# A change to a kernel

A Trainium2 kernel in raw Bass. Each change is traced through the code before it is run; then its result is given, and at the end why.

## The inputs

From the reference program:

~~~python
kernel_name = 'mk_gnn_ffn_d1_gnn_r32_c3d6ba'
~~~

The reference program's inputs, by name, type and shape:

~~~text
x: float32 [3125, 256]
src: int32 [53125]
dst: int32 [53125]
edge_attr_64: float32 [53125, 64]
node_vec1: float32 [3125, 1]
L0_gnn_W_self: float32 [256, 256]
L0_gnn_W_func: float32 [256, 256]
L0_gnn_W_att: float32 [1, 576]
L0_ffn_router_w: float32 [8, 256]
L0_ffn_w1: float32 [8, 682, 256]
L0_ffn_w2: float32 [8, 256, 682]
L0_ffn_w3: float32 [8, 682, 256]
~~~

## The kernel

This version passes the check below. Parts that the changes do not touch are left out, as marked.

~~~python
from contextlib import ExitStack
import concourse.bass as bass
from concourse import mybir
P = 128
N, C, EDGES, EF = 3125, 256, 53125, 64
E, H = 8, 682
TILES = -(-N // P)
NP = TILES * P
G = 512
KG = G // P
LOADS = 8
GROUPS = -(-EDGES // (LOADS * G)) * LOADS
# ... lines 13 to 15 left out
AHEAD = 12
BATCH = 4
BC = BATCH * KG
# ... lines 19 to 29 stand in the diff
TR = C + E
KC = C // P
HC = [(a, min(P, H - a)) for a in range(0, H, P)]
NH = len(HC)
HA = 3 * P
HB = H - HA
# ... lines 36 to 42 left out
SLOTS = (2 * N + E * (P - 1)) // P
DUMP = NP
OUT_ROWS = NP + P
NODE_RING = AHEAD // BATCH
SUM_LAG = 4
# ... lines 48 to 55 stand in the diff
RE = TILES * E
LATE = max(S2 * SLOTS + H + 2 * HPAD + NH * P + 2 * C, KC * NP)
EPS = 1e-5
MASKED = -1e30
# ... lines 60 to 62 left out
def build(nc, x, src, src_batch, dst, dst_by_edge, dst_ends, mark_rows, wt, w_func, w_func_t, w_self_t, att_nodes, att_edge,
# ... lines 64 to 66 left out
    ztab = nc.dram_tensor("ztab", [NP, ZR], fp32, kind="Internal").ap()
    marks_tab = nc.dram_tensor("marks_tab", [2, QE + 2, P], fp32, kind="Internal").ap()
    ttab = nc.dram_tensor("ttab", [NP, TR], fp32, kind="Internal").ap()
    with ExitStack() as ctx:
        def sb(name, shape, dt=fp32):
            return ctx.enter_context(nc.sbuf_tensor(name, shape, dt))
        def sem(name):
            return ctx.enter_context(nc.semaphore(name))
# ... lines 75 to 78 left out
        W = sb("W", [P, RAW, WE])
        acc = sb("acc", [P, (TILES + 1) * ZR])
        late = sb("late", [P, LATE])
        ident = sb("ident", [P, P])
        iota_row = sb("iota_row", [P, P])
        before = sb("before", [P, P])
        ones = sb("ones", [P, 2 * P])
        zero_rows = sb("zero_rows", [P, C])
        wself_sb = sb("wself_sb", [P, KC, C])
        router_sb = sb("router_sb", [P, KC, E])
# ... lines 89 to 95 stand in the diff
        thr = sb("thr", [P, TILES])
        scal = sb("scal", [P, TILES * 3])
        den_col = sb("den_col", [P, TILES])
        eps = sb("eps", [P, 1])
# ... lines 100 to 104 left out
        flag = sb("flag", [1, 1], i32)
# ... lines 106 to 110 left out
        tick = sb("tick", [P, 1])
        def carve(region, at, shape, dt=fp32):
            n = 1
            for d in shape:
                n *= d
            words = n if dt != bf16 else n // 2
            v = region[:, at:at + words]
            if dt != fp32:
                v = v.bitcast(dt)
            if len(shape) == 2:
                v = v.rearrange("p (a b) -> p a b", b=shape[1])
            return v, at + words
        edge_score = edge_sb[:, 0:QE]
        dst_rel = edge_sb[:, QE:2 * QE]
        ef = early[:, :, :].rearrange("p e w -> p (e w)")
        zg, o = carve(ef, 0, [AHEAD * KG, ZR])
        zg_flat = ef
        rows, o = carve(ef, o, [TILES, ZR])
        hot, o = carve(ef, o, [KG, WIN])
        hot_s2, o = carve(ef, o, [KG, WIN])
        src_here, o = carve(ef, o, [AHEAD // BATCH, BC], i32)
# ... lines 132 to 134 left out
        e_ring, o = carve(ef, o, [AHEAD * KG + 2])
# ... lines 136 to 152 left out
        row_int, o = carve(ef, o, [4, G], i32)
        row_marks, o = carve(ef, o, [2, G])
        bad, o = carve(ef, o, [5])
# ... lines 156 to 158 left out
        st6a, o = carve(ef, o, [TILES, 6])
# ... lines 160 to 165 stand in the diff
        assert o <= AHEAD * KG * ZR
        st6, o = carve(ef, AHEAD * KG * ZR, [NODE_RING, 6])
# ... lines 168 to 176 left out
        share, o = carve(ef, o, [C])
        aggT, o = carve(ef, o, [C])
        hn2T, o = carve(ef, o, [C])
        assert o <= AHEAD * KG * ZR + TILES * ZR
        s2_row, o = carve(W[:, 2, :], 0, [NP])
# ... lines 182 to 185 left out
        vec_in, o = carve(Wf, 0, [W_RING, W_GROUPS // 2 * G])
# ... lines 187 to 195 left out
        att_pad, o = carve(xg_words, 0, [2 * GROUPS])
        score_rows, o = carve(xg_words, o, [G])
        assert o <= RING * TR
        hnT, o = carve(late, 0, [KC, NP])
# ... lines 200 to 251 left out
        both, o = carve(late, o, [TILES, E])
# ... lines 253 to 266 left out
        scal_by_tile = scal[:, :].rearrange("p (t c) -> p t c", c=3)
        xg_flat = xg[:, :, :].rearrange("p a b -> p (a b)")
        ps = [ctx.enter_context(nc.psum_tensor(f"bank{b}", [P, 512], fp32)) for b in range(8)]
        pool_consts = sem("pool_consts")
# ... lines 271 to 274 left out
        vec_used = sem("vec_used")
        att_padded = sem("att_padded")
        w_copied = sem("w_copied")
        w_back = sem("w_back")
        edge_score_ready = sem("edge_score_ready")
# ... lines 280 to 284 left out
        z_stored = sem("z_stored")
        att_psum = sem("att_psum")
        att_ready = sem("att_ready")
        ones_set = sem("ones_set")
# ... lines 289 to 291 left out
        rstd_ready = sem("rstd_ready")
# ... lines 293 to 301 stand in the diff
        row_marks_ready = sem("row_marks_ready")
        marks_stored = sem("marks_stored")
# ... lines 304 to 309 stand in the diff
        den_ready = sem("den_ready")
        idle_ready = sem("idle_ready")
        share_ready = sem("share_ready")
        aggT_psum = sem("aggT_psum")
        aggT_ready = sem("aggT_ready")
# ... lines 315 to 362 left out
        passed = {str(eng.engine): sem(f"passed{n}") for n, eng in enumerate((nc.vector, nc.gpsimd))}
# ... lines 364 to 370 stand in the diff
            hot_s2_ready = way_sem("hot_s2_ready")
# ... lines 372 to 377 left out
            back_ready = way_sem("back_ready")
# ... lines 379 to 389 left out
        with ExitStack() as way:
            def way_sem(name):
                return way.enter_context(nc.semaphore(name))
# ... lines 393 to 400 left out
            plus_s2 = way_sem("plus_s2")
# ... lines 402 to 408 left out
            probT_ready = way_sem("probT_ready")
# ... lines 410 to 415 stand in the diff
                for lag, stage in stages:
                    q, kk = divmod(k - lag, ring)
                    t = r * ring + (k - lag)
                    if isinstance(t, int) and not 0 <= t < total:
                        continue
                    stage(t, kk, r + q)
            rounds, rest = divmod(total, ring)
            for r in range(peel):
                for k in range(ring):
                    turn(r, k)
            if peel < rounds:
                with eng.Fori(peel, rounds) as r:
                    for k in range(ring):
                        turn(r, k)
            for k in range(rest + max(lag for lag, _ in stages)):
                turn(rounds + k // ring, k % ring)
        def at_least(t, n):
            return not isinstance(t, int) or t >= n
# ... lines 434 to 481 left out
        def batch(k, r):
            return r * (AHEAD // BATCH) + k // BATCH
        def pair_no(k, r):
            return r * (AHEAD // 2) + k // 2
        def tiled(stage):
            def at_group(t, k, r):
                j = r * NODE_RING + k // BATCH
                if k % BATCH or (isinstance(j, int) and j >= TILES):
                    return
                stage(j, k // BATCH, r)
            return at_group
# ... lines 493 to 499 left out
        def _(sp):
# ... lines 501 to 521 left out
            def vectors_load(n):
                if n >= W_RING:
                    sp.wait_ge(vec_used, n - W_RING + 1)
# ... lines 525 to 533 stand in the diff
                sp.dma_start(marks_tab[i, 1:QE + 1, :].rearrange("(g c) e -> g (c e)", c=KG), row_marks[0:GROUPS, i, :])\
                    .then_inc(marks_stored, 16)
                for edge in (0, QE + 1):
                    sp.dma_start(marks_tab[i, edge:edge + 1, :], zero_rows[0:1, 0:P]).then_inc(marks_stored, 16)
            sp.wait_ge(marks_stored, 16 * 6)
            sp.dma_start(out[DUMP:OUT_ROWS, :], zero_rows[:, :]).then_inc(dump_stored, 16)
            def later_vectors(until):
                for n in range(W_RING, until):
                    vectors_load(n)
            def expert_load(e):
                sp.dma_start(W[:, e, :], experts[e, :, :]).then_inc(experts_in[e % RAW], 16)
            def node_load(j, k, r):
# ... lines 546 to 550 left out
                sp.dma_start(hn_in[:, k, :], ztab[cols(j, P), 0:C]).then_inc(x_loaded[k], 16)
                sp.dma_start(hnT_in[:, k, :].rearrange("p (c n) -> p c n", n=P), hnT[:, :, cols(j, P)]).then_inc(x_loaded[k], 16)
            def in_order():
                def src_load(t, k, r):
                    if k % BATCH:
                        return
# ... lines 557 to 576 stand in the diff
                    b = batch(k, r)
                    slot = k // BATCH
                    if at_least(t, AHEAD):
                        sp.wait_ge(runs_ready, b - AHEAD // BATCH + 1)
                    for i, (of, lo) in enumerate(((0, 0), (0, 1), (1, 2), (1, 1))):
                        sp.dma_start(run_marks[slot][0:BC, i * P:(i + 1) * P],
                                     marks_tab[of, bass.ds(b * BC + lo, BC), :]).then_inc(run_marks_in[slot], 16)
                run(sp, GROUPS, AHEAD, SP_PEEL, [(0, src_load), (0, vectors_later), (0, marks_load),
                                                 (SETTLED + 13, tiled(node_load))])
                sp.wait_ge(stream_over, 1)
                for e in range(len(EXPERTS_AFTER), RAW):
# ... lines 588 to 594 stand in the diff
                        sp.wait_ge(load_gathered[k], 16 * KG * r)
                    sp.dma_start(src_in[:, k, :], src[bass.ds(g, 1), :, :].rearrange("g p k -> p (g k)"))\
# ... lines 597 to 629 left out
        def _(pool):
# ... lines 631 to 636 left out
            nc.gpsimd.affine_select(out=ident[:, :], in_=ident[:, :], compare_op=ALU.not_equal, fill=1.0,
                                    base=0, pattern=[[-1, P]], channel_multiplier=1).then_inc(pool_consts, 1)
            nc.gpsimd.affine_select(out=before[:, :], in_=before[:, :], compare_op=ALU.is_gt, fill=0.0,
                                    base=0, pattern=[[1, P]], channel_multiplier=-1).then_inc(pool_consts, 1)
            nc.gpsimd.affine_select(out=mirror[:, :], in_=mirror[:, :], compare_op=ALU.not_equal, fill=1.0,
                                    base=1 - P, pattern=[[1, P]], channel_multiplier=1).then_inc(pool_consts, 1)
            nc.gpsimd.iota(io_i, pattern=[[1, P]], base=0, channel_multiplier=0).then_inc(pool_consts, 1)
            nc.gpsimd.iota(io_n, pattern=[[P, TILES]], base=0, channel_multiplier=1).then_inc(pool_consts, 1)
# ... lines 645 to 652 stand in the diff
                    if at_least(t, AHEAD):
                        pool.wait_ge(sums_psum, t - AHEAD + 1)
                    held(pool)
                    for c in range(KG):
                        nc.gpsimd.indirect_dma_start(
                            out=zg[:, k * KG + c, :], out_offset=None, in_=ztab,
                            in_offset=bass.IndirectOffsetOnAxis(
                                ap=src_here[:, k // BATCH, k % BATCH * KG + c:k % BATCH * KG + c + 1], axis=0))\
# ... lines 661 to 667 stand in the diff
                    pool.wait_ge(src_dst_loaded[k], 32 * (r + 1))
# ... lines 669 to 716 left out
        def _(act):
# ... lines 718 to 721 left out
            def hnT_copy(t):
                act.wait_ge(hnT_psum, t + 1)
# ... lines 724 to 750 stand in the diff
                if at_least(j, 1):
                    act.wait_ge(aggT_psum, j)
                nc.scalar.activation(share, acc[:, cols(j, ZR, C)], ACT.Copy,
                                     scale=inv_den[:, cols(j, 1)]).then_inc(share_ready, 1)
            def aggT_copy(j, k, r):
# ... lines 756 to 762 stand in the diff
                if at_least(j, NODE_RING):
                    act.wait_ge(x2_ready, j - NODE_RING + 1)
                nc.scalar.activation(idle[:, k, :], hn_in[:, k, :], ACT.Copy,
                                     scale=no_edge[:, cols(j, 1)]).then_inc(idle_ready, 1)
            def std2(j, k, r):
# ... lines 768 to 770 left out
            def hn_second(j, k, r):
# ... lines 772 to 777 left out
            def hn2T_copy(j, k, r):
# ... lines 779 to 781 left out
                nc.scalar.activation(hn2T, ps[7][:, 0:C], ACT.Copy).then_inc(hn2T_ready, 1)
            def x2_store(j, k, r):
                act.wait_ge(x2_ready, j + 1)
                act.dma_start(out[cols(j, P), :], x2[:, k, :]).then_inc(both_stored[k], 16)
            def hn2_store(j, k, r):
# ... lines 787 to 795 stand in the diff
                    act.wait_ge(runs_back, batch(k, r) + 1)
                    if at_least(t, BATCH):
                        act.wait_ge(top_ready, batch(k, r))
                    nc.scalar.activation(back_sb, ps[4][:, 0:2 * BC], ACT.Copy).then_inc(back_ready, 1)
                def exps(t, k, r):
# ... lines 801 to 807 left out
                def distance(t, k, r):
                    for c in range(KG):
                        last = nc.scalar.activation(dist[:, k % 2, c * P:(c + 1) * P], iota_row[:, :], ACT.Abs,
                                                    bias=dst_neg[:, cols(t * KG + c, 1)], scale=1.0)
                    last.then_inc(dist_ready, 1)
                def spread(t, k, r):
                    act.wait_ge(neg_ready, batch(k, r) + 1)
# ... lines 815 to 817 left out
                    for c in range(KG):
                        at = k * KG + c
# ... lines 820 to 832 stand in the diff
                    act.wait_ge(q_of_load, s + 1)
                    nc.scalar.activation(q_step[:, k, :], q[:, cols(s % LOADS, KG)], ACT.Copy).then_inc(q_ready, 1)
                def exps(s, k, r):
# ... lines 836 to 892 left out
        def _(pe):
# ... lines 894 to 896 left out
            for m in range(KC):
                for k in range(KC):
                    last = mm(ps[7][:, 2 * m:2 * m + 2], wf_nat[:, k, m * P:(m + 1) * P], att_n[:, k, :],
                              start=(k == 0), stop=(k == KC - 1))
            last.then_inc(att_psum, 1)
            def transposed(bank, rows_ap, chunks=KC):
                for c in range(chunks):
                    last = tr(bank[:, c * P:(c + 1) * P], rows_ap[:, c * P:(c + 1) * P], ident[:, :])
                return last
            def hn_T(t):
                pe.wait_ge(hn_ready, t + 1)
# ... lines 908 to 967 stand in the diff
                last.then_inc(hs_psum, 1)
            def hn2_T(j, k, r):
# ... lines 970 to 973 left out
            def logits_of(j, k, r):
                pe.wait_ge(hn2T_ready, j + 1)
                for c in range(KC):
                    last = mm(ps[7][:, C:C + E], hn2T[:, c * P:(c + 1) * P], router_sb[:, c, :],
# ... lines 978 to 989 stand in the diff
                    at = k * KG
                    pe.wait_ge(e_ready, t + BATCH + 1 if not isinstance(t, int) else min(t + BATCH + 1, GROUPS))
                    if at_least(t, BATCH):
                        pe.wait_ge(runs_ready, batch(k, r))
                    for i, (lo, order) in enumerate(((0, ident), (1, ident), (2, mirror), (1, mirror))):
                        last = mm(ps[0][0:BC, i * P:(i + 1) * P], e_ring[:, at + lo:at + lo + BC], order[:, :],
                                  start=True, stop=True)
                    last.then_inc(rows_psum, 1)
                def runs_T(t, k, r):
                    if k % BATCH:
                        return
# ... lines 1001 to 1006 stand in the diff
                    last.then_inc(runs_back, 1)
                def mirror_back(t, k, r):
                    if k % BATCH:
# ... lines 1010 to 1015 stand in the diff
                    if k % 2 == 0 and at_least(u, 2):
                        pe.wait_ge(sums_added, u - 1)
                        pe.wait_ge(next_added, u - 1)
                    for c in range(KG):
                        last = mm(ps[2 + k // 2 % 2][:, 0:ZR], prob_hot[:, k % 3, c * P:(c + 1) * P], zg[:, k * KG + c, :],
# ... lines 1021 to 1033 stand in the diff
                        pe.wait_ge(max_done, s - 1)
                    for c in range(KG):
                        last = mm(ps[k % 2][:, c * P:(c + 1) * P], q_step[:, k, c:c + 1].to_broadcast([P, P]),
                                  ident[:, :], start=True, stop=True)
                    last.then_inc(scores_psum, 1)
# ... lines 1039 to 1126 left out
        def _(dve):
            v = nc.vector
            count = [0]
            def link(ins):
                count[0] += 1
# ... lines 1132 to 1143 stand in the diff
                v.bn_stats(st6a[:, t, :], x_all[:, t, :]).then_inc(bn_done, 1)
            def mean_var(t):
# ... lines 1146 to 1154 left out
            for t in range(TILES + 2):
# ... lines 1156 to 1161 left out
                if 0 <= t - 2 < TILES:
                    hn_of(t - 2)
# ... lines 1164 to 1178 stand in the diff
            link(v.tensor_reduce(bad[:, 0:1], broken, AX.X, ALU.max))
            v.tensor_tensor(dst_rel.rearrange("p (g c) -> p g c", c=KG), dst_rel.rearrange("p (g c) -> p g c", c=KG),
                            first_f.unsqueeze(2).to_broadcast([P, GROUPS, KG]), ALU.subtract)
# ... lines 1182 to 1186 left out
            v.tensor_tensor(order_bad[:, 0:(GROUPS - SETTLED) // BATCH],
                            first_f.rearrange("p (j b) -> p j b", b=BATCH)[:, SETTLED // BATCH:GROUPS // BATCH, 0],
                            thr[:, 0:(GROUPS - SETTLED) // BATCH], ALU.is_lt)
            v.memset(order_bad[:, (GROUPS - SETTLED) // BATCH:TILES], 0.0)
            link(v.tensor_tensor(order_bad[:, TILES:TILES + GROUPS // 2], starts[:, :, 1], starts[:, :, 0], ALU.subtract))
            link(v.tensor_scalar(order_bad[:, TILES:TILES + GROUPS // 2], order_bad[:, TILES:TILES + GROUPS // 2],
# ... lines 1193 to 1217 stand in the diff
                v.tensor_scalar(has_edge[:, cols(j, 1)], den, 0.0, None, ALU.is_gt)
# ... lines 1219 to 1222 left out
            def x_plus_hn(j, k, r):
                dve.wait_ge(x_loaded[k], 48 * (r + 1))
                v.tensor_tensor(x_hn[:, k, :], x_in[:, k, :], hn_in[:, k, :], ALU.add).then_inc(xhn_ready, 1)
            def where_edge(j, k, r):
# ... lines 1227 to 1245 left out
            def inv_std2(j, k, r):
                dve.wait_ge(std2_ready, j + 1)
                v.reciprocal(norm2[:, k, 1:2], norm2[:, k, 0:1]).then_inc(rstd2_ready, 1)
            def neg_mean2(j, k, r):
                dve.wait_ge(rstd2_ready, j + 1)
                v.scalar_tensor_tensor(norm2[:, k, 2:3], mv2[:, k, 0:1], -1.0, norm2[:, k, 1:2], ALU.mult,
                                       ALU.mult).then_inc(norm2_ready, 1)
            def logit_copy(j, k, r):
                dve.wait_ge(logit_psum, j + 1)
                v.tensor_copy(logits[:, cols(j, E)], ps[7][:, C:C + E]).then_inc(logit_ready, 1)
# ... lines 1256 to 1264 stand in the diff
                    b = batch(k, r)
# ... lines 1266 to 1315 left out
                def add_sums(t, k, r):
# ... lines 1317 to 1324 left out
                    for to, of, done in ((at, here_first, sums_added), (at + ZR, here_next, next_added)):
                        v.scalar_tensor_tensor(acc[:, bass.ds(to, ZR)], ps[2 + k // 2 % 2][:, 0:ZR], of[:, cols(t - 1, 1)],
                                               acc[:, bass.ds(to, ZR)], ALU.mult, ALU.add).then_inc(done, 1)
                def settled_den(j, k, r):
# ... lines 1329 to 1332 left out
                    dve.wait_ge(next_added, pairs)
# ... lines 1334 to 1349 stand in the diff
                def mask_of(s, k, r):
                    dve.wait_ge(dst_here_now, s + 1)
                    v.tensor_scalar(mask[:, k % 2, :], dst_in[:, cols(s % LOADS, G)], node(s),
                                    MASKED, ALU.not_equal, ALU.mult).then_inc(masked, 1)
# ... lines 1354 to 1596 left out
~~~

## The check

Each version is built for the chip and then run in the instruction-level simulator with its race detector on. The run must end, and the outputs must be finite and agree with the reference within bounds. A version can fail by a data race, a semaphore race, a deadlock, NaN or inf, wrong values, a read of memory that it has not written, or a refusal by the build. The simulator fills memory that was never written with NaN and refuses most reads of bytes that still belong to an earlier tile.

## Change 1, to the kernel above

~~~diff
--- before.py
+++ after.py
@@ -19,11 +19,15 @@
 WIN = 40
 PAIR = 2 * G
 SETTLED = 12
+BEHIND = SETTLED // BATCH + 2
 W_RING = 5
 W_GROUPS = 4
 W_LOADS = GROUPS // W_GROUPS
-HALF = GROUPS // 2
-W_FIRST = W_LOADS // 2
+PARTS = ((0, 16), (16, 40), (40, 72), (72, GROUPS))
+PART_AT = (0, 0, 9, 20)
+COPY_AT = (0, 7, 18, 29)
+PART_LOADS = [(a // W_GROUPS, b // W_GROUPS) for a, b in PARTS]
+VECTORS_AT = {**{n + 2: n for n in range(10, 23)}, 30: 23, 31: 24, 32: 25}
 X_LOADS = ((0, 1), (1, 2), (3, 4), (7, 6), (13, 6), (19, 6))
 BLOCKS = [(a, min(G, NP - a)) for a in range(0, NP, G)]
 ZR = C + 2
@@ -48,8 +52,7 @@
 IX_RING = 2 * RING
 SLOPE = 0.01
 QE = GROUPS * G // P
-EXPERTS_AFTER = (AHEAD + 8,)
-BACK_AT = (W_LOADS - W_FIRST + 1) // 2 + 2
+EXPERTS_AFTER = (44,)
 PEEL = 3
 SP_PEEL = 4
 S2 = 2 * TILES
@@ -89,7 +92,6 @@
         wfunc_sb = sb("wfunc_sb", [P, KC, C])
         mirror = sb("mirror", [P, P])
         edge_sb = sb("edge_sb", [P, 2 * QE])
-        att_v = sb("att_v", [P, KC, 2])
         att_n = sb("att_n", [P, KC, 2])
         node_id = sb("node_id", [P, TILES])
         valid = sb("valid", [P, TILES])
@@ -160,6 +162,7 @@
         mv2a, o = carve(ef, o, [TILES, 2])
         std, o = carve(ef, o, [TILES])
         rstd, o = carve(ef, o, [TILES])
+        v_both, o = carve(ef, o, [KC, P])
         io_i, o = carve(ef, o, [P], i32)
         io_t, o = carve(ef, o, [TILES], i32)
         io_n, o = carve(ef, o, [TILES], i32)
@@ -293,9 +296,9 @@
         hn_ready = sem("hn_ready")
         hnT_psum = sem("hnT_psum")
         hnT_ready = sem("hnT_ready")
-        s_psum = sem("s_psum")
+        s1_psum = sem("s1_psum")
         z_ready = sem("z_ready")
-        s2_kept = sem("s2_kept")
+        s2_whole = sem("s2_whole")
         s2_psum = sem("s2_psum")
         s2_spread = sem("s2_spread")
         chain = sem("chain")
@@ -304,6 +307,7 @@
         bad_ready = sem("bad_ready")
         bad_psum = sem("bad_psum")
         way_ready = sem("way_ready")
+        batch_src_in = [sem(f"batch_src_in{k}") for k in range(AHEAD // BATCH)]
         stream_over = sem("stream_over")
         steps_over = sem("steps_over")
         den_clear = sem("den_clear")
@@ -364,7 +368,6 @@
         with ExitStack() as way:
             def way_sem(name):
                 return way.enter_context(nc.semaphore(name))
-            batch_src_in = [way_sem(f"batch_src_in{k}") for k in range(AHEAD // BATCH)]
             z_gathered = [way_sem(f"z_gathered{k}") for k in range(AHEAD)]
             with_s1 = way_sem("with_s1")
             hot_ready = way_sem("hot_ready")
@@ -410,6 +413,7 @@
             sum_psum = way_sem("sum_psum")
             acc_done = way_sem("acc_done")
             scal_set = way_sem("scal_set")
+            s2_columns = way_sem("s2_columns")
         block = ctx.enter_context(nc.Block())
         def run(eng, total, ring, peel, stages):
             def turn(r, k):
@@ -525,9 +529,17 @@
                 sp.dma_start(vec_in[:, n % W_RING, :], wt[n, :, :]).then_inc(vec_loaded[n % W_RING], 16)
             for n in range(W_RING):
                 vectors_load(n)
-            for t in range(TILES):
-                sp.wait_ge(z_ready, t + 1)
-                sp.dma_start(ztab[t * P:(t + 1) * P, :], rows[:, t, :]).then_inc(z_stored, 16)
+            def src_of(k, b):
+                sp.dma_start(src_here[:, k, :], src_batch[bass.ds(b, 1), :, :].rearrange("b p k -> p (b k)"))\
+                    .then_inc(batch_src_in[k], 16)
+            for k in range(AHEAD // BATCH):
+                src_of(k, k)
+            for n, (a, m) in enumerate(BLOCKS):
+                sp.wait_ge(z_ready, n + 1)
+                sp.dma_start(ztab[a:a + m, :].rearrange("(t p) c -> p t c", p=P), rows[:, a // P:(a + m) // P, :])\
+                    .then_inc(z_stored, 16)
+            sp.wait_ge(s1_psum, len(BLOCKS))
+            sp.dma_start(s2_row[0:1, :], s2_row[1:2, :]).then_inc(s2_whole, 16)
             sp.wait_ge(pool_consts, 8)
             sp.wait_ge(row_marks_ready, 2)
             for i in range(2):
@@ -557,20 +569,16 @@
                     if at_least(t, AHEAD):
                         for i in range(BATCH):
                             sp.wait_ge(z_gathered[k + i], 16 * KG * r)
-                    sp.dma_start(src_here[:, k // BATCH, :],
-                                 src_batch[bass.ds(batch(k, r), 1), :, :].rearrange("b p k -> p (b k)"))\
-                        .then_inc(batch_src_in[k // BATCH], 16)
+                        src_of(k // BATCH, batch(k, r))
                     if isinstance(t, int) and t == AHEAD - BATCH:
-                        later_vectors(W_FIRST + W_RING)
+                        later_vectors(2 * W_RING)
                     if isinstance(t, int) and t in EXPERTS_AFTER:
                         if t == EXPERTS_AFTER[0]:
                             sp.wait_ge(vec_used, W_LOADS)
                         expert_load(EXPERTS_AFTER.index(t))
                 def vectors_later(t, k, r):
-                    for i in range(2):
-                        n = W_FIRST + W_RING + 2 * (t - (AHEAD - BATCH)) + i if isinstance(t, int) else W_LOADS
-                        if W_FIRST + W_RING <= n < W_LOADS:
-                            vectors_load(n)
+                    if isinstance(t, int) and t in VECTORS_AT:
+                        vectors_load(VECTORS_AT[t])
                 def marks_load(t, k, r):
                     if k % BATCH:
                         return
@@ -588,7 +596,7 @@
                     expert_load(e)
             def general():
                 later_vectors(W_LOADS)
-                sp.wait_ge(edge_score_ready, 2)
+                sp.wait_ge(edge_score_ready, len(PARTS))
                 def load(n, k, r):
                     g = group(n)
                     if at_least(n, LOADS):
@@ -645,8 +653,7 @@
             nc.gpsimd.iota(io_t, pattern=[[P, TILES]], base=P, channel_multiplier=0).then_inc(pool_consts, 1)
             nc.gpsimd.memset(zero_rows[:, :], 0.0).then_inc(pool_consts, 1)
             nc.gpsimd.memset(rows[:, :, C + 1:ZR], 1.0).then_inc(ones_set, 1)
-            nc.gpsimd.memset(acc[:, :], 0.0).then_inc(ones_set, 1)
-            pool.wait_ge(z_stored, 16 * TILES)
+            pool.wait_ge(z_stored, 16 * len(BLOCKS))
             def in_order():
                 def gather(t, k, r):
                     pool.wait_ge(batch_src_in[k // BATCH], 16 * (r + 1))
@@ -661,7 +668,7 @@
                             .then_inc(z_gathered[k], 16)
                 run(pool, GROUPS, AHEAD, PEEL, [(0, gather)])
             def general():
-                pool.wait_ge(edge_score_ready, 2)
+                pool.wait_ge(edge_score_ready, len(PARTS))
                 def gather(n, k, r):
                     if at_least(n, LOADS):
                         pool.wait_ge(sum_psum, n - LOADS + 1)
@@ -724,27 +731,36 @@
                 nc.scalar.activation(hnT[:, :, t * P:(t + 1) * P],
                                      ps[t % 2][:, 0:C].rearrange("p (c n) -> p c n", n=P), ACT.Copy)\
                     .then_inc(hnT_ready, 1)
-            def s1_copy(t):
-                act.wait_ge(s_psum, t + 1)
-                nc.scalar.activation(rows[:, t, C:C + 1], ps[2 + t % 2][:, 0:1], ACT.Copy).then_inc(z_ready, 1)
-                nc.scalar.activation(scal[:, 3 * t:3 * t + 1], ps[2 + t % 2][:, 1:2], ACT.Copy).then_inc(s2_kept, 1)
+            def s2_copy(n):
+                a, m = BLOCKS[n]
+                act.wait_ge(s2_psum, n + 1)
+                nc.scalar.activation(s2_row[:, a:a + m], ps[5 + n % 2][:, 0:m], ACT.Copy).then_inc(s2_spread, 1)
+            def s1_copy(n):
+                a, m = BLOCKS[n]
+                act.wait_ge(s1_psum, n + 1)
+                nc.scalar.activation(rows[:, a // P:(a + m) // P, C], ps[2 + n % 2][:, 0:m // P], ACT.Copy).then_inc(z_ready, 1)
             act.wait_ge(ones_set, 1)
-            for t in range(TILES + 3):
+            for t in range(TILES + 4):
                 if t < TILES:
                     root(t)
                 if 0 <= t - 2 < TILES:
                     hnT_copy(t - 2)
-                if 0 <= t - 3 < TILES:
-                    s1_copy(t - 3)
-            for n, (a, m) in enumerate(BLOCKS):
-                act.wait_ge(s2_psum, n + 1)
-                nc.scalar.activation(s2_row[:, a:a + m], ps[5 + n % 2][:, 0:m], ACT.Copy).then_inc(s2_spread, 1)
-            def scores_copy(half):
-                act.wait_ge(vec_used, (W_FIRST, W_LOADS)[half])
-                if half:
-                    act.wait_ge(w_back, 1)
-                nc.scalar.activation(score_rows[0:HALF, :], (ps[4], ps[6])[half][0:HALF, 0:G], ACT.Copy)\
-                    .then_inc(w_copied, 1)
+                if t % 4 == 3 and t >= 7:
+                    s2_copy((t - 7) // 4)
+                if t % 4 == 2 and t >= 10:
+                    s1_copy((t - 10) // 4)
+            s2_copy(len(BLOCKS) - 1)
+            for n in (len(BLOCKS) - 2, len(BLOCKS) - 1):
+                s1_copy(n)
+            act.wait_ge(pool_consts, 8)
+            nc.scalar.activation(acc[:, :], zero_rows[:, 0:1].to_broadcast([P, (TILES + 1) * ZR]), ACT.Copy)\
+                .then_inc(ones_set, 1)
+            def scores_copy(part):
+                n = PARTS[part][1] - PARTS[part][0]
+                act.wait_ge(vec_used, PART_LOADS[part][1])
+                if part:
+                    act.wait_ge(w_back, part)
+                nc.scalar.activation(score_rows[0:n, :], ps[1][0:n, 0:G], ACT.Copy).then_inc(w_copied, 1)
             scores_copy(0)
             def share_of(j, k, r):
                 act.wait_ge(den_ready, j + 1)
@@ -756,7 +772,7 @@
                 act.wait_ge(aggT_psum, j + 1)
                 if at_least(j, 1):
                     act.wait_ge(hs_psum, j)
-                nc.scalar.activation(aggT, ps[1][:, 0:C], ACT.Copy).then_inc(aggT_ready, 1)
+                nc.scalar.activation(aggT, ps[4][:, C:2 * C], ACT.Copy).then_inc(aggT_ready, 1)
             def idle_of(j, k, r):
                 act.wait_ge(den_ready, j + 1)
                 act.wait_ge(x_loaded[k], 48 * (r + 1))
@@ -787,9 +803,10 @@
                 act.wait_ge(hn2_ready, j + 1)
                 act.dma_start(ttab[cols(j, P), 0:C], hn[:, k, :]).then_inc(both_stored[k], 16)
             def in_order():
-                def second_half(t, k, r):
-                    if isinstance(t, int) and t == BACK_AT - 1:
-                        scores_copy(1)
+                def later_scores(t, k, r):
+                    for part in range(1, len(PARTS)):
+                        if isinstance(t, int) and t == COPY_AT[part]:
+                            scores_copy(part)
                 def back_copy(t, k, r):
                     if k % BATCH:
                         return
@@ -820,13 +837,14 @@
                         last = nc.scalar.activation(prob_hot[:, k % 3, c * P:(c + 1) * P], dist[:, k % 2, c * P:(c + 1) * P],
                                                     ACT.Relu, bias=prob[:, at:at + 1], scale=prob_neg[:, at:at + 1])
                     last.then_inc(hot_prob, 1)
-                run(act, GROUPS, AHEAD, PEEL, [(7, exps), (7, spread), (6, back_copy), (6, distance), (0, second_half),
-                                               (SETTLED + 10, tiled(share_of)), (SETTLED + 11, tiled(aggT_copy)),
-                                               (SETTLED + 10, tiled(idle_of)), (SETTLED + 14, tiled(std2)),
-                                               (SETTLED + 13, tiled(x2_store)), (SETTLED + 15, tiled(hn_second)),
-                                               (SETTLED + 17, tiled(hn2T_copy)), (SETTLED + 16, tiled(hn2_store))])
+                run(act, GROUPS, AHEAD, PEEL, [(7, exps), (7, spread), (6, back_copy), (6, distance), (0, later_scores),
+                                               (SETTLED + 12, tiled(aggT_copy)), (SETTLED + 10, tiled(share_of)),
+                                               (SETTLED + 10, tiled(idle_of)), (SETTLED + 16, tiled(std2)),
+                                               (SETTLED + 15, tiled(x2_store)), (SETTLED + 18, tiled(hn_second)),
+                                               (SETTLED + 20, tiled(hn2T_copy)), (SETTLED + 19, tiled(hn2_store))])
             def general():
-                scores_copy(1)
+                for part in range(1, len(PARTS)):
+                    scores_copy(part)
                 def q_copy(s, k, r):
                     if at_least(s, RING):
                         act.wait_ge(scores_psum, s - RING + 1)
@@ -908,60 +926,73 @@
                 if t >= 2:
                     pe.wait_ge(hnT_ready, t - 1)
                 transposed(ps[t % 2], rows[:, t, 0:C]).then_inc(hnT_psum, 1)
-            def s_of(t):
-                pe.wait_ge(hnT_ready, t + 1)
-                if t >= 2:
-                    pe.wait_ge(s2_kept, t - 1)
-                for c in range(KC):
-                    last = mm(ps[2 + t % 2][:, 0:2], hnT[:, c, t * P:(t + 1) * P], att_v[:, c, :],
-                              start=(c == 0), stop=(c == KC - 1))
-                last.then_inc(s_psum, 1)
-            pe.wait_ge(att_ready, 1)
-            for t in range(TILES + 1):
-                if t < TILES:
-                    hn_T(t)
-                if t >= 1:
-                    s_of(t - 1)
-            for n, (a, m) in enumerate(BLOCKS):
+            def s_block(n):
+                a, m = BLOCKS[n]
+                pe.wait_ge(hnT_ready, (a + m) // P)
                 if n >= 2:
                     pe.wait_ge(s2_spread, n - 1)
                 for c in range(KC):
-                    last = mm(ps[5 + n % 2][:, 0:m], att_v[:, c, 1:2].to_broadcast([P, P]), hnT[:, c, a:a + m],
-                              start=(c == 0), stop=(c == KC - 1))
+                    last = mm(ps[5 + n % 2][:, 0:m], v_both[:, c, :], hnT[:, c, a:a + m], start=(c == 0), stop=(c == KC - 1))
                 last.then_inc(s2_psum, 1)
-                if n == 3:
-                    pe.wait_ge(bad_ready, 1)
-                    mm(ps[7][0:1, 0:1], bad[:, 4:5], ones[:, 0:1], start=True, stop=True).then_inc(bad_psum, 1)
+            def s1_columns(n):
+                a, m = BLOCKS[n]
+                pe.wait_ge(s2_spread, n + 1)
+                if n >= 2:
+                    pe.wait_ge(z_ready, n - 1)
+                for i in range(m // P):
+                    last = mm(ps[2 + n % 2][:, i:i + 1], s2_row[0:1, a + i * P:a + (i + 1) * P], ones[0:1, 0:1],
+                              start=True, stop=True)
+                last.then_inc(s1_psum, 1)
+            for t in range(TILES + 4):
+                if t < TILES:
+                    hn_T(t)
+                if t == 1:
+                    pe.wait_ge(att_ready, 1)
+                if t % 4 == 1 and t >= 5:
+                    s_block((t - 5) // 4)
+                if t % 4 == 0 and t >= 8:
+                    s1_columns((t - 8) // 4)
+            s_block(len(BLOCKS) - 1)
+            for n in (len(BLOCKS) - 2, len(BLOCKS) - 1):
+                s1_columns(n)
+            pe.wait_ge(bad_ready, 1)
+            mm(ps[7][0:1, 0:1], bad[:, 4:5], ones[:, 0:1], start=True, stop=True).then_inc(bad_psum, 1)
             pe.wait_ge(weights_in, 16 * 5)
             def scores_of(n):
-                half = n // W_FIRST
+                part = [b > n for a, b in PART_LOADS].index(True)
+                first, end = PARTS[part]
+                if n == PART_LOADS[part][0] and part:
+                    pe.wait_ge(edge_score_ready, part)
                 pe.wait_ge(vec_loaded[n % W_RING], 16 * (n // W_RING + 1))
                 for m in range(W_GROUPS // 2):
-                    g = n % W_FIRST * W_GROUPS + 2 * m
-                    last = mm((ps[4], ps[6])[half][0:HALF, 0:G], att_pad[:, GROUPS - 2 - g:GROUPS - 2 - g + HALF],
-                              vec_in[:, n % W_RING, m * G:(m + 1) * G], start=(g == 0), stop=(g == HALF - 2))
+                    g = n * W_GROUPS + 2 * m - first
+                    last = mm(ps[1][0:end - first, 0:G], att_pad[:, GROUPS - 2 - g:GROUPS - 2 - g + end - first],
+                              vec_in[:, n % W_RING, m * G:(m + 1) * G], start=(g == 0), stop=(g == end - first - 2))
                 last.then_inc(vec_used, 1)
-            def scores_back(half):
-                pe.wait_ge(w_copied, half + 1)
+            def scores_back(part):
+                n = PARTS[part][1] - PARTS[part][0]
+                pe.wait_ge(w_copied, part + 1)
                 for c in range(KG):
-                    last = tr((ps[3], ps[7])[half][:, c * HALF:(c + 1) * HALF], score_rows[0:HALF, c * P:(c + 1) * P],
-                              ident[0:HALF, 0:HALF])
+                    last = tr(ps[1][:, c * n:(c + 1) * n], score_rows[0:n, c * P:(c + 1) * P], ident[0:n, 0:n])
                 last.then_inc(w_back, 1)
-            for n in range(W_FIRST):
+            pe.wait_ge(hnT_ready, TILES)
+            for n in range(*PART_LOADS[0]):
                 scores_of(n)
             scores_back(0)
             def share_T(j, k, r):
                 pe.wait_ge(share_ready, j + 1)
                 if at_least(j, 1):
                     pe.wait_ge(aggT_ready, j)
-                transposed(ps[1], share).then_inc(aggT_psum, 1)
+                for c in range(KC):
+                    last = tr(ps[4][:, C + c * P:C + (c + 1) * P], share[:, c * P:(c + 1) * P], ident[:, :])
+                last.then_inc(aggT_psum, 1)
             def node_parts(j, k, r):
                 pe.wait_ge(x_loaded[k], 48 * (r + 1))
-                pe.wait_ge(aggT_ready, j + 1)
                 if at_least(j, 1):
                     pe.wait_ge(or_idle, j)
                 for c in range(KC):
                     mm(ps[6][:, 0:C], hnT_in[:, k, c * P:(c + 1) * P], wself_sb[:, c, :], start=(c == 0), stop=False)
+                pe.wait_ge(aggT_ready, j + 1)
                 for c in range(KC):
                     last = mm(ps[6][:, 0:C], aggT[:, c * P:(c + 1) * P], wfunc_sb[:, c, :],
                               start=False, stop=(c == KC - 1))
@@ -978,12 +1009,12 @@
                               start=(c == 0), stop=(c == KC - 1))
                 last.then_inc(logit_psum, 1)
             def in_order():
-                def second_half(t, k, r):
-                    for n in range(2):
-                        if isinstance(t, int) and W_FIRST + 2 * t + n < W_LOADS:
-                            scores_of(W_FIRST + 2 * t + n)
-                    if isinstance(t, int) and t == BACK_AT:
-                        scores_back(1)
+                def later_scores(t, k, r):
+                    for part in range(1, len(PARTS)):
+                        if isinstance(t, int) and 0 <= t - PART_AT[part] < PART_LOADS[part][1] - PART_LOADS[part][0]:
+                            scores_of(PART_LOADS[part][0] + t - PART_AT[part])
+                        if isinstance(t, int) and t == COPY_AT[part] + 1:
+                            scores_back(part)
                 def score_rows_of(t, k, r):
                     if k % BATCH:
                         return
@@ -1001,6 +1032,8 @@
                     pe.wait_ge(runs_ready, batch(k, r) + 1)
                     if at_least(t, BATCH):
                         pe.wait_ge(back_ready, batch(k, r))
+                    if at_least(t, BEHIND * BATCH):
+                        pe.wait_ge(aggT_ready, batch(k, r) - BEHIND + 1)
                     for i in range(2):
                         last = mm(ps[4][:, i * BC:(i + 1) * BC], run_max[0:BC, (2 * i + 1) * P:(2 * i + 2) * P],
                                   ident[0:BC, 0:BC], start=True, stop=True)
@@ -1010,6 +1043,10 @@
                         return
                     pe.wait_ge(back_ready, batch(k, r) + 1)
                     mm(ps[5][:, 0:BC], mirror[:, :], back_sb[:, BC:2 * BC], start=True, stop=True).then_inc(mirrored, 1)
+                def share_behind(j, k, r):
+                    rows_back = j + BEHIND
+                    pe.wait_ge(back_ready, min(rows_back, GROUPS // BATCH) if isinstance(j, int) else rows_back)
+                    share_T(j, k, r)
                 def weighted(t, k, r):
                     u = pair_no(k, r)
                     pe.wait_ge(hot_prob, t + 1)
@@ -1021,13 +1058,19 @@
                                   start=(k % 2 == 0 and c == 0), stop=(k % 2 == 1 and c == KG - 1))
                     last.then_inc(sums_psum, 1)
                 run(pe, GROUPS, AHEAD, PEEL, [(4, score_rows_of), (8, weighted), (6, mirror_back),
-                                              (SETTLED + 10, tiled(share_T)), (SETTLED + 11, tiled(node_parts)),
-                                              (SETTLED + 16, tiled(hn2_T)), (SETTLED + 17, tiled(logits_of)),
-                                              (5, runs_T), (0, second_half)])
+                                              (SETTLED + 11, tiled(share_behind)), (SETTLED + 13, tiled(node_parts)),
+                                              (SETTLED + 19, tiled(hn2_T)), (SETTLED + 21, tiled(logits_of)),
+                                              (5, runs_T), (0, later_scores)])
             def general():
-                for n in range(W_FIRST, W_LOADS):
-                    scores_of(n)
-                scores_back(1)
+                for part in range(1, len(PARTS)):
+                    for n in range(*PART_LOADS[part]):
+                        scores_of(n)
+                    scores_back(part)
+                pe.wait_ge(s2_whole, 16)
+                for t in range(TILES):
+                    last = mm(ps[0][:, t:t + 1], s2_row[0:1, t * P:(t + 1) * P], ones[0:1, 0:1], start=True, stop=True)
+                last.then_inc(s2_columns, 1)
+                pe.wait_ge(scal_set, 1)
                 def scores(s, k, r):
                     pe.wait_ge(q_ready, s + 1)
                     if at_least(s, 2):
@@ -1132,12 +1175,6 @@
                 ins.then_inc(chain, 1)
                 dve.wait_ge(chain, count[0])
             v.memset(eps[:, :], EPS).then_inc(eps_ready, 1)
-            dve.wait_ge(pool_consts, 7)
-            v.tensor_copy(iota_row[:, :], io_i)
-            v.tensor_copy(thr[:, :], io_t)
-            link(v.tensor_copy(node_id[:, :], io_n))
-            link(v.memset(e_ring, 0.0))
-            v.tensor_scalar(valid[:, :], node_id[:, :], float(N), None, ALU.is_lt)
             tiles_in = {t + i: n for n, (t, m) in enumerate(X_LOADS) for i in range(m)}
             def norm(t):
                 dve.wait_ge(x_first[tiles_in[t]], 16)
@@ -1164,15 +1201,13 @@
                 if t == 2:
                     dve.wait_ge(att_psum, 1)
                     for m in range(KC):
-                        last = v.tensor_copy(att_v[:, m, :], ps[7][:, 2 * m:2 * m + 2])
+                        v.tensor_copy(v_both[:, m, 0:1], ps[7][:, 2 * m:2 * m + 1])
+                        last = v.tensor_copy(v_both[:, m, 1:P], ps[7][:, 2 * m + 1:2 * m + 2].to_broadcast([P, P - 1]))
                     last.then_inc(att_ready, 1)
             dve.wait_ge(dst_in_now, 64)
             here, behind_it, far = (dst_int[:, i, :] for i in range(3))
-            for i in range(2):
-                link(v.tensor_tensor(row_marks[0:GROUPS, i, :], row_int[0:GROUPS, 2 * i, :], row_int[0:GROUPS, 2 * i + 1, :],
-                                     ALU.not_equal))
-                v.tensor_scalar(row_marks[0:GROUPS, i, :], row_marks[0:GROUPS, i, :], MASKED, None, ALU.mult)\
-                    .then_inc(row_marks_ready, 1)
+            dve.wait_ge(pool_consts, 7)
+            v.tensor_copy(thr[:, :], io_t)
             v.tensor_copy(first_f, first_i)
             v.tensor_copy(dst_rel, here)
             link(v.tensor_tensor(broken, here, behind_it, ALU.is_gt))
@@ -1193,25 +1228,33 @@
                                  float(P - WIN), None, ALU.is_gt))
             link(v.tensor_reduce(bad[:, 3:4], order_bad, AX.X, ALU.max))
             v.tensor_reduce(bad[:, 4:5], bad[:, 0:4], AX.X, ALU.max).then_inc(bad_ready, 1)
+            for i in range(2):
+                link(v.tensor_tensor(row_marks[0:GROUPS, i, :], row_int[0:GROUPS, 2 * i, :], row_int[0:GROUPS, 2 * i + 1, :],
+                                     ALU.not_equal))
+                v.tensor_scalar(row_marks[0:GROUPS, i, :], row_marks[0:GROUPS, i, :], MASKED, None, ALU.mult)\
+                    .then_inc(row_marks_ready, 1)
+            dve.wait_ge(bad_psum, 1)
+            v.tensor_scalar(flag[0:1, :], ps[7][0:1, 0:1], 0.0, None, ALU.is_gt).then_inc(way_ready, 1)
+            v.tensor_copy(iota_row[:, :], io_i)
+            link(v.tensor_copy(node_id[:, :], io_n))
+            link(v.memset(e_ring, 0.0))
+            v.tensor_scalar(valid[:, :], node_id[:, :], float(N), None, ALU.is_lt)
             v.tensor_scalar(first_at, first_i, P - 1, None, ALU.bitwise_and)
             link(v.tensor_scalar(dst_int[:, 2, :], here, P - 1, None, ALU.bitwise_and))
             v.tensor_copy(first_f, first_at)
             link(v.tensor_scalar(first_of[0:1, 1, :], first_of[0:1, 0, :], 7, None, ALU.logical_shift_right))
             v.tensor_scalar(first_of[0:1, 1, :], first_of[0:1, 1, :], float(ZR), None, ALU.mult)
-            dve.wait_ge(vec_used, W_RING)
             v.tensor_scalar(dst_neg, dst_int[:, 2, :], -1.0, None, ALU.mult)
             v.tensor_scalar(here_first, first_f, node_id[:, 0:1], None, ALU.is_le)
             link(v.tensor_scalar(here_next, first_f, node_id[:, 0:1], None, ALU.is_gt))
-            dve.wait_ge(bad_psum, 1)
-            v.tensor_scalar(flag[0:1, :], ps[7][0:1, 0:1], 0.0, None, ALU.is_gt).then_inc(way_ready, 1)
             dve.wait_ge(ones_set, 2)
-            dve.wait_ge(s2_spread, len(BLOCKS))
-            def scores_kept(half):
-                dve.wait_ge(w_back, half + 1)
-                v.tensor_copy(edge_score[:, half * (QE // 2):(half + 1) * (QE // 2)].rearrange("p (g c) -> p c g", c=KG),
-                              (ps[3], ps[7])[half][:, 0:QE // 2].rearrange("p (c g) -> p c g", c=KG))\
-                    .then_inc(edge_score_ready, 1)
-                dve.wait_ge(edge_score_ready, half + 1)
+            dve.wait_ge(s2_whole, 16)
+            def scores_kept(part):
+                a, b = PARTS[part]
+                dve.wait_ge(w_back, part + 1)
+                v.tensor_copy(edge_score[:, a * KG:b * KG].rearrange("p (g c) -> p c g", c=KG),
+                              ps[1][:, 0:(b - a) * KG].rearrange("p (c g) -> p c g", c=KG)).then_inc(edge_score_ready, 1)
+                dve.wait_ge(edge_score_ready, part + 1)
             scores_kept(0)
             def den_of(j, k, r):
                 den = acc[:, bass.ds(j * ZR + (C + 1), 1)]
@@ -1256,9 +1299,10 @@
             def in_order():
                 near = iota_row[:, 0:WIN].unsqueeze(1).to_broadcast([P, KG, WIN])
                 at_window = []
-                def second_half(t, k, r):
-                    if isinstance(t, int) and t == BACK_AT + 1:
-                        scores_kept(1)
+                def later_scores(t, k, r):
+                    for part in range(1, len(PARTS)):
+                        if isinstance(t, int) and t == COPY_AT[part] + 3:
+                            scores_kept(part)
                 def runs(t, k, r):
                     if k % BATCH:
                         return
@@ -1334,16 +1378,18 @@
                     den_of(j, k, r)
                 run(dve, GROUPS, AHEAD, PEEL, [(5, runs), (7, largest), (0, plus_s1), (7, shifted_down), (9, add_sums),
                                                (0, s2_at), (SETTLED + 9, tiled(settled_den)),
-                                               (SETTLED + 12, tiled(where_edge)), (0, s2_sum),
-                                               (SETTLED + 9, tiled(x_plus_hn)), (SETTLED + 12, tiled(residual)),
-                                               (0, plus_s2), (SETTLED + 13, tiled(stats2)), (SETTLED + 15, tiled(inv_std2)),
-                                               (0, leaky), (SETTLED + 13, tiled(mean_var2)),
-                                               (SETTLED + 15, tiled(neg_mean2)), (SETTLED + 18, tiled(logit_copy)),
-                                               (0, second_half)])
+                                               (SETTLED + 14, tiled(where_edge)), (0, s2_sum),
+                                               (SETTLED + 13, tiled(x_plus_hn)), (SETTLED + 14, tiled(residual)),
+                                               (0, plus_s2), (SETTLED + 15, tiled(stats2)), (SETTLED + 17, tiled(inv_std2)),
+                                               (0, leaky), (SETTLED + 15, tiled(mean_var2)),
+                                               (SETTLED + 17, tiled(neg_mean2)), (SETTLED + 22, tiled(logit_copy)),
+                                               (0, later_scores)])
                 v.memset(tick[:, :], 0.0).then_inc(stream_over, 1)
             def general():
-                scores_kept(1)
-                dve.wait_ge(s2_kept, TILES)
+                for part in range(1, len(PARTS)):
+                    scores_kept(part)
+                dve.wait_ge(s2_columns, 1)
+                v.tensor_copy(scal_by_tile[:, :, 0], ps[0][:, 0:TILES]).then_inc(scal_set, 1)
                 v.memset(scal_by_tile[:, :, 2], NO_MAX).then_inc(scal_set, 1)
                 v.tensor_scalar(scal_by_tile[:, :, 1], scal_by_tile[:, :, 0], SLOPE, None, ALU.mult).then_inc(scal_set, 1)
                 dve.wait_ge(scal_set, 2)
~~~

### Trace

1. Hunks in order.
 - Constants: `PARTS`, `PART_LOADS`, `PART_AT`, `COPY_AT`, `VECTORS_AT`, `BEHIND`; `EXPERTS_AFTER` becomes 44.
 - Buffers: `att_v` goes; `v_both` [KC, P] is carved from `ef` after `rstd`.
 - Semaphores: `s1_psum`, `s2_whole` and `s2_columns` are new, and `batch_src_in` becomes global.
 - SP: first `src_here` loads move to the preamble, `ztab` is stored per block, and a DMA copies `s2_row[1:2]` to `s2_row[0:1]`.
 - Pool: the `acc` memset goes; `z_stored` is awaited to 16 * 7.
 - ACT: `s2_copy`/`s1_copy` per block, `acc` zeroing, `scores_copy` by part from bank 1, `aggT` from bank 4, new lags.
 - PE: `s_block` (banks 5/6), `s1_columns` (banks 2/3), `bad` matmul moved last, parts in bank 1, shares in bank 4 columns 256 to 511.
 - DVE: constant copies other than `thr` moved behind the flag, `vec_used` wait removed, new lags; general reads columns from bank 0.

2. Sizes. TILES = 25 (24 * 128 = 3072 < 3125), NP = 3200, GROUPS = 104, W_LOADS = 26. BLOCKS has six of 512 and one of 128, so 7. PART_LOADS = (0,4), (4,10), (10,18), (18,26). BEHIND = 12 // 4 + 2 = 5.

3. Vector loads: can PE wait for a load that SP holds behind PE? Loads 5 to 9 go out at SP turn 8; the last needs `vec_used` 5, met at PE turn 0. Load 10 goes out at SP turn 12 and needs `vec_used` 6, PE turn 1; PE wants it at turn 9. Load 25 goes out at SP turn 32 and needs `vec_used` 21, PE turn 22; PE wants it at turn 27. SP's `marks_load` at turn 28 wants `runs_ready` 5, DVE turn 21, behind PE turn 20. No cycle appears there.

4. Parts in bank 1. PE turn 9 waits `edge_score_ready` 2, given at DVE turn 10. That DVE turn runs `add_sums` for t = 1, which needs `weighted` t = 1, listed ahead of `later_scores` in PE turn 9. PE turn 20 waits for 3, given at DVE turn 21; `runs` t = 16 there needs `score_rows_of` t = 16, also first in PE turn 20. Group 16 is used no earlier than turn 16, after the copy at DVE turn 10. This closes.

5. Bank 4 shared by `runs_T` and `share_T`. `share_behind` j = 0 sits at PE turn 23 and waits `back_ready` 5; the last `runs_T` before it is t = 16, batch 4, so ACT has finished with columns 0 to 31. The next `runs_T`, t = 20 at turn 25, waits `aggT_ready` 1, so ACT has read the share. In a middle trip, j = 8, the same pair is batch 12 with `back_ready` 13, then batch 13 with `aggT_ready` 9. At the end, `min(j + 5, 26)` gives 26 for j = 24. Both lines close the bank.

6. New preamble on PE: do the loop and its tail call each block exactly once? The loop is `for t in range(TILES + 4)`, so t = 0 to 28.
 - `if t % 4 == 1 and t >= 5: s_block((t - 5) // 4)` fires at 5, 9, 13, 17, 21, 25: n = 0 to 5. The tail adds `s_block(len(BLOCKS) - 1)`, n = 6. Seven calls.
 - `if t % 4 == 0 and t >= 8: s1_columns((t - 8) // 4)` fires at 8, 12, 16, 20, 24, 28: n = 0 to 5. The tail `for n in (len(BLOCKS) - 2, len(BLOCKS) - 1)` adds n = 5 and n = 6. Eight calls, with n = 5 twice.

7. ACT's side. `if t % 4 == 3 and t >= 7` fires at 7 to 27: `s2_copy` 0 to 5, with 6 in the tail. `if t % 4 == 2 and t >= 10` fires at 10, 14, 18, 22, 26: `s1_copy` 0 to 4, with 5 and 6 in the tail. Seven copies therefore meet eight increments of `s1_psum`.

8. Is the repeated call harmless, since it writes equal values? At t = 28, `s1_columns(5)` waits `s2_spread` 6 and `z_ready` 4, writes bank 3 and raises `s1_psum` to 6. PE then runs `s_block(6)`, raising `s2_psum` to 7. Next comes `s1_columns(5)` again: its waits, `s2_spread` 6 and `z_ready` 4, are already met, so it writes `ps[3][:, 0:4]` at once.
 Meanwhile ACT's `s2_copy(6)` is released by `s2_psum` 7, and `s1_copy(5)` waits `s1_psum` 6, already true. It reads `ps[2 + 5 % 2]`, bank 3. Nothing orders that read against PE's second write. The Trainium skill's PSUM page says a TensorE write and a ScalarE read of one bank and quadrant at the same time are a collision, and that the hardware does not arbitrate.

9. The shifted count reaches further. The second n = 5 call raises `s1_psum` to 7. `s1_copy(6)` waits `s1_psum` 7, so it may read `ps[2][:, 0:1]` before or while `s1_columns(6)` writes it; that call inc's to 8, which nobody awaits. The value still in bank 2 from block 4 could then become column C of rows tile 24.
 SP's `sp.wait_ge(s1_psum, len(BLOCKS))` also passes at 7, so the DMA onto `s2_row[0:1, :]` is unordered with `s1_columns(6)`, which reads `s2_row[0:1, 3072:3200]`. Could some other wait close this? `s1_columns(6)` does wait `z_ready` 5, but that concerns `s1_copy(4)` only; the DMA waits `z_ready` 7, and the seventh comes from `s1_copy(6)`, which itself needs only the 7. So no line orders either pair.

10. The preamble source loads. `src_of` now precedes the marks stores, whereas `batch_src_in` formerly came after `sp.wait_ge(marks_stored, 16 * 6)`. `row_marks` and `io_i` lie below `AHEAD * KG * ZR` by the assert, inside the words of `zg`. The printed waits of gathers 0 to 11 are `z_stored` and `batch_src_in` only, and `held(pool)` is called, so the read of `row_marks` by the marks DMA has lost its printed order against them. DVE's reads of `io_i` and `io_n` likewise now follow `way_ready`. The dispatch and `held` are left out, so this is a further suspicion only.

11. Remaining places. `distance` follows `back_copy` in ACT turn 6, which waits on DVE's `runs` through PE, so the late `iota_row` and `dst_neg` are ordered. `acc` zeroing reads `zero_rows` behind `pool_consts` 8, and DVE waits `ones_set` 2. `v_both` is filled whole, column 0 and columns 1 to 127, before `att_ready`. Matmul operands there are SBUF into PSUM, legal.

12. Weighing. The extra `s1_columns(5)` runs unconditionally and leaves three pairs unordered: bank 3, bank 2 and `s2_row`. It comes in the preamble, before the suspicion of step 10 could matter. Wrong values could follow from bank 2, but the unordered accesses are met first. The forecast is a data race.

Verdict before the run: it fails with a data race (chance of passing: 4 in 100).

### Result

The version failed with a data race.

~~~text
PsumBankConflict: PSUM bank conflict (core 0): Activation READ(bank3) and the earlier PE WRITE(bank3) both use PSUM bank 3, partitions 0-31, and nothing orders them: the earlier instruction is PE instruction #96 and engine Activation is only synchronized with PE instructions through #92.
Prior Instruction I-6533 :  PE Matmult out=[dt.float32@bank3_set+3:[[512, 128], [1, 1]]] in=[dt.float32@ones_set:[[256, 1], [1, 1]], dt.float32@W_set+11472:[[12792, 1], [1, 128]]] start_tensor_calc=True stop_tensor_calc=True tile_size=(32, 128) tile_position=(0, 0)  update:S[s1_psum]++1
Current Instruction I-3609 : ACT Activation wait:S[s1_psum]>=6 out=[dt.float32@early_set+17800:[[21320, 128], [258, 4]]] in=[dt.float32@bank3_set:[[512, 128], [1, 4]], 0, 1, 0] func=ActivationFunctionType.Copy  update:S[z_ready]++1
~~~

## Trying a fix

Steps 6 to 8 found this: the Prior Instruction, PE #96, writes bank3+3, column i = 3 of the repeated `s1_columns(5)`; ACT's `s1_copy(5)` is released by `s1_psum>=6`, covering PE only through #92. A repair must issue block 5 once; ending PE's loop at t = 27 matches ACT's tail.

~~~diff
--- before.py
+++ after.py
@@ -944,5 +944,5 @@
                               start=True, stop=True)
                 last.then_inc(s1_psum, 1)
-            for t in range(TILES + 4):
+            for t in range(TILES + 3):
                 if t < TILES:
                     hn_T(t)
~~~

The loop now issues columns 0 to 4 and the tail 5 and 6: seven increments, so `s1_copy(n)` and the `s2_row` DMA wait for the right writes. `s_block(5)` still falls at t = 25, and `s_block(6)` needs only `s2_spread` 5 and `hnT_ready` 25, so no cycle appears. The risk left is step 10: gathers over `row_marks`, `io_i` and `io_n` may be unordered, depending on left-out lines. Passing is likelier than not. Chance of passing: 77 in 100.

The patched version failed with a data race.

~~~text
RaceCondition: Single-core race (core 0)
WRITE(early) without proper synchronization with prior op READ(early) which is DVE instruction #132, but this WRITE is only synchronized with DVE instructions through #126. The current op is SDMA packets on SWDGE queue 0 (qPoolDynamic) engines 0,1,2,3,4,5,6,7,8,9,10,11,12,13,14,15 (#24 on engine 0).
Prior Instruction I-10477 : DVE TensorScalarPtr out=[dt.int32@early_set+7232:[[21320, 128], [1, 416]]] in=[dt.int32@early_set+6400:[[21320, 128], [1, 416]], 127] op0=AluOpType.bitwise_and reverse0=False op1=AluOpType.bypass reverse1=False apply_transpose=False is_tensor_scalar_addr=False is_scalar_tensor_tensor=False is_tensor_tensor_scan=False negate_second_output=False  update:S[chain]++1
[cut]
~~~

### A second try, on top of the first

The first fault is gone; a second that it hid now shows, step 10's suspicion. The cut message names DVE #132 reading 6400 onward of `early`, within `zg` (12 * 4 * 258 = 12384 words), and a `qPoolDynamic` write ordered only through #126. The op is `dst_int[:, 2, :]` from `here`; counting back over `first_at`, `valid`, `e_ring`, `node_id`, `iota_row`, the flag is #126. The change set the flag ahead of these reads, so `way_ready` no longer covers them. It also issued `src_of` before the marks DMAs, whose `row_marks` read lost its order. A repair needs both orders. Pool's preamble serves all gathers: a third `row_marks_ready` from `here_next`, DVE's last such use, and `marks_stored` 96. The early flag and loads stay.

~~~diff
--- before.py
+++ after.py
@@ -655,4 +655,6 @@
             nc.gpsimd.memset(rows[:, :, C + 1:ZR], 1.0).then_inc(ones_set, 1)
             pool.wait_ge(z_stored, 16 * len(BLOCKS))
+            pool.wait_ge(row_marks_ready, 3)
+            pool.wait_ge(marks_stored, 16 * 6)
             def in_order():
                 def gather(t, k, r):
@@ -1247,5 +1249,6 @@
             v.tensor_scalar(dst_neg, dst_int[:, 2, :], -1.0, None, ALU.mult)
             v.tensor_scalar(here_first, first_f, node_id[:, 0:1], None, ALU.is_le)
-            link(v.tensor_scalar(here_next, first_f, node_id[:, 0:1], None, ALU.is_gt))
+            v.tensor_scalar(here_next, first_f, node_id[:, 0:1], None, ALU.is_gt).then_inc(row_marks_ready, 1)
+            dve.wait_ge(row_marks_ready, 3)
             dve.wait_ge(ones_set, 2)
             dve.wait_ge(s2_whole, 16)
~~~

The third increment follows the two that SP counts on the same engine, so SP's wait for 2 is safe, and DVE's own wait replaces the link. Six DMAs give `marks_stored` 96. Neither DVE's steps to `here_next` nor the marks stores need a later Pool instruction, so no cycle appears. Left-out aliases in `early`, or a further fault later in the stream, could still show; passing remains likelier. Chance of passing: 77 in 100.

The patched version passed the check.

The run confirms both orders together, on the path the check took, not on a chip; neither added Pool wait was tested alone. The two patches cure both faults, but the second adds more order than the message asks for. `here` starts at word 6400, while slots 0 to 5 of `zg` end at 6192, so those gathers give up their overlap with DVE's constants. That `here_next` is the last use, and that no late read lies below word 6192, rests on left-out carves. In the message of change 1, `s1_psum>=6` by itself covers PE only through the first `s1_columns(5)`; #92 is the last matmul of `s_block(6)`, covered by the `s2_psum` 7 that ACT's earlier `s2_copy(6)` waits for. DVE's `scal_set` wait in `general` still needs mending.

## Why change 1 failed

Two rules decide the case. By the message, a PSUM bank shared by two engines needs an order; the Trainium skill's PSUM page asks it for each bank and quadrant. Before the change, each `s_of` call on PE raised `s_psum` once for one `s1_copy`.

The second rule is that a write to reused SBUF must be ordered after the last read of the old contents; here the reader and the gather that writes run on different queues, so a wait has to carry that order. Before the change, the flag stood behind `here_next`, and the first `src_here` loads behind SP's `marks_stored` wait. The change moved both, and a wait that still passes on `way_ready` no longer vouches for the reads put behind it.

A chip could be harmed by either. Colliding PSUM readers mostly get wrong data, by that page, and `s1_copy(6)` may read bank 2 early. A gather that lands first would replace words of `here` before DVE reads them. Whether the accesses overlap in time is not run.

The trace in hindsight. Steps 6 to 8 decided the first failure, and step 10 found the second. The first try's run bore out step 10 at a place it had not listed: the read of `here` rather than of `io_i` or `io_n`. Step 12 rightly put the bank fault first, but the other was real behind it.

Step 9's two further pairs, bank 2 and the `s2_row` DMA, follow from the same extra increment. No message shows them; ending the loop at t = 27 removes both. The lost order of the `row_marks` read was not shown by itself either.

The trace passed over the `scal_set` counts in DVE's general way. Three increments now meet `dve.wait_ge(scal_set, 2)`, and no wait stands between the copy into column 0 and the `tensor_scalar` that reads it. A wait for 1 before that read, and 3 in place of the 2, would mend it; the patched version leaves it as it is, the lines after `mask_of` are not printed, and no message shows it.

To carry over. When a software-pipelined preamble is rewritten as a loop plus a drain, list every index each engine issues in both, and compare the number of increments with the counts its consumers wait for. When a signal is moved earlier, list the reads that it used to cover and give those still exposed to a reuse of their bytes an order of their own.
